# A change to a kernel

A Trainium2 kernel in Tile for eight cores. Each change is traced through the code before it is run; then its result is given, and at the end why.

## The inputs

From the reference program:

~~~python
kernel_name = 'mk_seq_postln_d1_jaxref_r8_14185c'
_drawn_inputs = setup_float32
def setup_float32(seed: int=0):
    np.random.seed(seed)
    _w = jnp.asarray
    def _L0_attn_setup():
        import jax, jax.numpy as jnp
        import numpy as np
        HIDDEN = 256
        NUM_HEADS = 16
        HEAD_SIZE = HIDDEN // NUM_HEADS
        SEQ = 256
        BATCH = 2
        def alibi_causal_bias(seq_len: int, num_heads: int) -> jnp.ndarray:
            i = jnp.arange(seq_len)[:, None]
            j = jnp.arange(seq_len)[None, :]
            dist = -(i - j).astype(jnp.float32)
            causal = jnp.where(j > i, -jnp.inf, 0.0)
            base = jnp.where(j > i, 0.0, dist) + causal
            if num_heads <= 8:
                slopes = jnp.asarray([1.0 / 2 ** k for k in range(num_heads)], jnp.float32)
            else:
                slopes = jnp.asarray([1.0 / 2 ** (k / 2) for k in range(num_heads)], jnp.float32)
            return slopes[None, :, None, None] * dist[None, None] * (j <= i)[None, None] + causal[None, None]
        key = jax.random.key(0)
        ks = jax.random.split(key, 3)
        sd = 1.0 / np.sqrt(HIDDEN)
        return {'x': jax.random.normal(ks[0], (BATCH, SEQ, HIDDEN), jnp.float32), 'Wqkv': jax.random.normal(ks[1], (HIDDEN, 3 * HIDDEN), jnp.float32) * sd, 'bqkv': jnp.zeros((3 * HIDDEN,), jnp.float32), 'Wo': jax.random.normal(ks[2], (HIDDEN, HIDDEN), jnp.float32) * sd, 'bo': jnp.zeros((HIDDEN,), jnp.float32)}
    _L0_attn_in = _L0_attn_setup()
    def _L0_ffn_setup():
        import jax, jax.numpy as jnp
        import numpy as np
        D_MODEL = 256
        D_EXPERT = 1024
        EPS = 1e-08
        def ternary_quant(w):
            scale = jnp.mean(jnp.abs(w)) + EPS
            q = jnp.clip(jnp.round(w / scale), -1.0, 1.0) * scale
            return w + jax.lax.stop_gradient(q - w)
        key = jax.random.key(0)
        k_x, k_up, k_gate, k_down = jax.random.split(key, 4)
        std_in = 1.0 / np.sqrt(D_MODEL)
        std_exp = 1.0 / np.sqrt(D_EXPERT)
        return {'x': jax.random.normal(k_x, (4, 256, D_MODEL), dtype=jnp.float32), 'W_up': jax.random.normal(k_up, (D_EXPERT, D_MODEL), dtype=jnp.float32) * std_in, 'W_gate': jax.random.normal(k_gate, (D_EXPERT, D_MODEL), dtype=jnp.float32) * std_in, 'W_down': jax.random.normal(k_down, (D_MODEL, D_EXPERT), dtype=jnp.float32) * std_exp}
    _L0_ffn_in = _L0_ffn_setup()
    _d = {'L0_attn_x': _L0_attn_in['x'], 'L0_attn_Wqkv': _L0_attn_in['Wqkv'], 'L0_attn_bqkv': _L0_attn_in['bqkv'], 'L0_attn_Wo': _L0_attn_in['Wo'], 'L0_attn_bo': _L0_attn_in['bo'], 'L0_ffn_W_up': _L0_ffn_in['W_up'], 'L0_ffn_W_gate': _L0_ffn_in['W_gate'], 'L0_ffn_W_down': _L0_ffn_in['W_down']}
    _x0 = _d['L0_attn_x']
    _d['L0_attn_x'] = jax.random.normal(jax.random.fold_in(jax.random.key(0), 1), (8, 512, 256), dtype=_x0.dtype)
    del _x0
    return _d
def setup_float32(seed=0):
    import zlib
    import numpy as np
    out = dict(_drawn_inputs(seed))
    spreads = {'L0_attn_bqkv': (0.0, 0.1), 'L0_attn_bo': (0.0, 0.1)}
    factors = {}
    for name, (base, spread) in spreads.items():
        noise = np.random.default_rng([zlib.crc32(name.encode()), seed]).standard_normal(out[name].shape)
        drawn = base * np.exp(spread * noise) if base else spread * noise
        out[name] = jnp.asarray(drawn.astype(out[name].dtype))
    for name, factor in factors.items():
        out[name] = (out[name] * factor).astype(out[name].dtype)
    return out
def setup_inputs():
    return {k: jnp.asarray(v).astype(jnp.bfloat16) for k, v in setup_float32(0).items()}
~~~

## The kernel

This version passes the check below. Lines that stand in the diff are not repeated here, as marked.

~~~python
import ml_dtypes
import numpy as np
import concourse.bass as bass
from concourse import mybir
BF = mybir.dt.bfloat16
F32 = mybir.dt.float32
I32 = mybir.dt.int32
ACT = mybir.ActivationFunctionType
ALU = mybir.AluOpType
AX = mybir.AxisListType
# ... lines 11 to 17 stand in the diff
        "L0_attn_x": (ALL8, None, None),
        "L0_ffn_W_up": (ALL8, None),
        "L0_ffn_W_gate": (ALL8, None),
        "L0_ffn_W_down": (None, ALL8),
    }
def _bf16_parts(v, n):
    parts, rest = [], np.float64(np.float32(v))
    for _ in range(n):
        p = np.float64(np.float32(rest).astype(ml_dtypes.bfloat16))
        parts.append(p)
        rest = rest - p
# ... lines 29 to 55 stand in the diff
        self.deps, self.alloc, self.frees = [d for d in deps if d], alloc, frees
        self.bank = self.start = self.end = None
def plan(ops, banks, hop=0.2, near=0.12, slack=0.05):
    free_at = {}
    pools = {c: {b: 0.0 for b in bs} for c, bs in banks.items()}
    left, order = list(ops), []
    while left:
        best = {}
        for op in left:
            if any(d.end is None for d in op.deps):
                continue
            eng0 = free_at.get(op.eng, 0.0)
            est = max([eng0] + [d.end + (near if d.eng == op.eng else hop) * (d.eng != "pe" or op.eng != "pe") for d in op.deps])
            if op.alloc:
                if not pools[op.alloc]:
                    continue
                est = max(est, min(pools[op.alloc].values()))
            best.setdefault(op.eng, []).append((est, op.prio, op))
        picks = []
        for cands in best.values():
            first = min(c[0] for c in cands)
            picks.append(min((c for c in cands if c[0] <= first + slack), key=lambda c: c[1]))
        est, _, op = min(picks, key=lambda c: (c[0], c[1]))
        if op.alloc:
            pool = pools[op.alloc]
            op.bank = min(pool, key=lambda k: pool[k])
            del pool[op.bank]
        op.start, op.end = est, est + op.cost
        free_at[op.eng] = op.end
        for a in op.frees:
            pools[a.alloc][a.bank] = op.end + hop
        left.remove(op)
        order.append(op)
    return order
def kernel(tc, ins, outs):
    nc = tc.nc
    x, wqkv, bqkv = ins["L0_attn_x"], ins["L0_attn_Wqkv"], ins["L0_attn_bqkv"]
# ... lines 93 to 105 stand in the diff
        const = ctx.enter_context(tc.tile_pool(name="const", bufs=1))
        work = ctx.enter_context(tc.tile_pool(name="work", bufs=2))
        ps = ctx.enter_context(tc.tile_pool(name="ps", bufs=1, space=bass.MemoryType.PSUM))
        flip = [0]
        def nexty():
            flip[0] ^= 1
            return "b5" if flip[0] else "b6"
        x_sb = const.tile([128, NT, D], BF, name="x_sb")
        tab = const.tile([128, 256], BF, name="tab")
        idn, tri = tab[:, 0:128], tab[:, 128:256]
        w_sb = const.tile([128, 2, 768], BF, name="w_sb")
# ... lines 117 to 129 stand in the diff
        v_sb = const.tile([128, NT, NH, 17], BF, name="v_sb")
        xT = const.tile([128, 2, 512], BF, name="xT")
        E = mybir.EngineType
        pre = ctx.enter_context(ExitStack())
        pre.enter_context(tc.manual_schedule(engines={E.PE, E.DVE, E.Activation, E.Pool, E.SP}))
        wq = wqkv[:, :].rearrange("(k p) c -> p k c", p=128)
        nc.sync.dma_start(out=x_sb[:], in_=x[0].rearrange("(t p) d -> p t d", p=128))
        nc.scalar.dma_start(out=w_sb[:, :, 0:512], in_=wq[:, :, 0:512])
# ... lines 138 to 166 stand in the diff
        nc.sync.dma_start(out=wo_sb[:], in_=wo[:, :].rearrange("(k p) c -> p k c", p=128))
        wps = ps.tile([128, 512], F32, name="wps", tag="b7")
        for _ in range(5):
            nc.tensor.matmul(wps[:], lhsT=warm[:, 0:128], rhs=warm[:], start=True, stop=True)
        for half in range(2):
            tp = ps.tile([128, 2, 256], BF, name="tp", tag=nexty())
            for kt in range(2):
                for t in range(2):
                    nc.tensor.transpose(tp[:, kt, t * 128:(t + 1) * 128], x_sb[:, 2 * half + t, kt * 128:(kt + 1) * 128], idn)
# ... lines 176 to 183 stand in the diff
        part = const.tile([128, 3], F32, name="part")
        junk = const.tile([128, 256], BF, name="junk")
        every = const.tile([1, 8, 3], F32, name="every")
        psum_s = const.tile([1, 3], F32, name="psum_s")
        tot = const.tile([128, 3], F32, name="tot")
        scl = const.tile([128, 3], F32, name="scl")
        thr = const.tile([128, 6], F32, name="thr")
        cy = const.tile([128, 2], F32, name="cy")
# ... lines 192 to 201 stand in the diff
        def weight_sums():
            for m in range(3):
                nc.scalar.activation(junk[:], wn[m], ACT.Abs, accum_out=part[:, m:m + 1])
        def weight_totals():
            p3 = ps.tile([1, 3], F32, name="p3", tag=nexty())
            nc.tensor.matmul(p3[:], lhsT=ones_col[:], rhs=part[:], start=True, stop=True)
            nc.vector.tensor_copy(psum_s[:], p3[:])
            with tc.collective(replica_groups=GROUP, shared_outs=[every[:]], sems=1) as cc:
                inc = gather(cc, 0, every[:], psum_s[:])
                spread(1, nc.gpsimd, (2, 3))
                cc.wait_inc(cc.sems[0], inc, acquire=[every[:]])
        def weight_scales():
            p24 = ps.tile([128, 24], F32, name="p24", tag=nexty())
            nc.tensor.matmul(p24[:], lhsT=ones_row[:], rhs=every[:].rearrange("p r f -> p (r f)"), start=True, stop=True)
            nc.vector.tensor_reduce(tot[:], p24[:].rearrange("p (r f) -> p f r", f=3), AX.X, ALU.add)
        def weight_thresholds():
            n = 1.0 / (1024 * 256)
            nc.vector.tensor_scalar(thr[:, 3:6], tot[:], -0.5 * n, -0.5e-8, ALU.mult, ALU.add)
            nc.vector.tensor_scalar(thr[:, 0:3], tot[:], 0.5 * n, 0.5e-8, ALU.mult, ALU.add)
            nc.vector.tensor_scalar(scl[:], tot[:], n, 1e-8, ALU.mult, ALU.add)
        def weight_quant(m):
            nc.vector.tensor_scalar(tern[:, 0, m, :], wn[m], thr[:, m:m + 1], None, ALU.is_gt)
            nc.vector.tensor_scalar(tern[:, 1, m, :], wn[m], thr[:, 3 + m:4 + m], -1.0, ALU.is_lt, ALU.mult)
        def weight_turn(o, m):
            o.tile = ps.tile([128, 256], F32, name="wt", tag="b%d" % o.bank)
# ... lines 227 to 274 stand in the diff
        flag = const.tile([1, 1], I32, name="flag")
        nc.vector.tensor_scalar(flag[:], bnd[:], 4.0 * 72.0, None, ALU.is_gt)
        weight_scales()
# ... lines 278 to 311 stand in the diff
        order = [0, 1, 2, 3]
        x1 = const.tile([128, NT, D], BF, name="x1")
        ob = const.tile([128, NT, D], BF, name="ob")
        incs, ops = {}, []
        def op(*args, **kw):
            ops.append(Op(*args, **kw))
            return ops[-1]
        def bank(o, shape, dtype, name):
            o.tile = ps.tile(shape, dtype, name=name, tag="b%d" % o.bank)
            return o.tile
        def keep_warm(o, n):
            wps = bank(o, [128, 512], F32, "wps")
            for _ in range(n):
                nc.tensor.matmul(wps[:], lhsT=warm[:, 0:128], rhs=warm[:], start=True, stop=True)
        def turned(src, name, prio, dep):
            res = work.tile([128, 2, 128], BF, name=name)
            def turn(o=None):
                pt = bank(tr, [128, 2, 128], BF, "tp2")
                for k in range(2):
                    nc.tensor.transpose(pt[:, k, :], src[:, k * 128:(k + 1) * 128], idn)
            tr = op("pe", 0.14, prio, turn, [dep], alloc="P")
            cp = op("dve", 0.2, prio, lambda: nc.vector.tensor_copy(res[:], tr.tile[:]), [tr], frees=[tr])
            return res, cp
        def norm(y_op, y_ready, res, dst, prio, last):
            st = work.tile([128, 6], F32, name="st")
            mv = work.tile([128, 2], F32, name="mv")
            ve = work.tile([128, 1], F32, name="ve")
            rs = work.tile([128, 1], F32, name="rs")
            if last:
                ready, src, fr = y_ready, (lambda: y_op.tile[:]), [y_op]
            else:
                s = work.tile([128, D], F32, name="s_res")
                ready = op("dve", 0.335, prio, lambda: nc.vector.tensor_tensor(s[:], y_op.tile[:], res, ALU.add), [y_ready], frees=[y_op])
                src, fr = (lambda: s[:]), []
            a = op("dve", 0.335, prio + 0.01, lambda: nc.vector.bn_stats(st[:], src()), [ready])
            a = op("dve", 0.08, prio + 0.02, lambda: nc.vector.bn_aggr(mv[:], st[:]), [a])
            a = op("dve", 0.07, prio + 0.03, lambda: nc.vector.tensor_scalar(ve[:], mv[:, 1:2], 1e-5, None, ALU.add), [a])
            a = op("pool", 0.51, prio + 0.04, lambda: nc.gpsimd.tensor_tensor(rs[:], ve[:], mhalf[:], ALU.pow), [a])
            return op("dve", 0.45 if last else 0.32, prio + 0.05,
                      lambda: nc.vector.tensor_scalar(dst, src(), mv[:, 0:1], rs[:], ALU.subtract, ALU.mult), [a], frees=fr)
        def post(it, o_sb, ready, prio):
            last = it == order[-1]
            y = None
            if last:
# ... lines 356 to 362 stand in the diff
                if not last:
                    bank(y, [128, D], F32, "y")
                for k in range(2):
                    nc.tensor.matmul(y.tile[:], lhsT=oT[:, k, :], rhs=wo_sb[:, k, :], start=k == 0 and not last, stop=k == 1)
            pr = op("pe", 0.27, prio(1), project, [c, y], alloc=None if last else "P")
            y = y or pr
            n1 = norm(y, pr, None if last else xb_t[it], x1[:, it, :], prio(1), last)
            if not last:
                ops[-6].deps.append(xb_op[it])
            else:
                kw = op("pe", 1.6, prio(1) + 0.9, lambda: keep_warm(kw, 6), [pr], alloc="S")
                op("pe", 0.0, prio(1) + 0.91, lambda: None, [kw], frees=[kw])
            xT1, c = turned(x1[:, it, :], "x1T", prio(2), n1)
            hs, ups = [], []
            for half in range(2):
                def up(o, half, which):
                    bank(o, [128, 512], F32, "ug"[which])
                    for e in range(4):
                        for k in range(2):
                            a = (2 * which + k) * 128
                            nc.tensor.matmul(o.tile[:, e * 128:(e + 1) * 128], lhsT=wall[:, half * 4 + e, a:a + 128], rhs=xT1[:, k, :], start=k == 0, stop=k == 1)
                q = prio(3 + (0.01 if last else 1) * half)
                u = op("pe", 0.54, q, None, [c, wall_op], alloc="P")
                g = op("pe", 0.54, q + 0.1, None, [c, wall_op, u], alloc="P")
                u.fn = lambda u=u, half=half: up(u, half, 0)
                g.fn = lambda g=g, half=half: up(g, half, 1)
                ups += [u, g]
                th = work.tile([128, 512], BF, name="th", bufs=4)
                h = work.tile([128, 512], BF, name="h", bufs=4)
                ta = op("act", 0.57, q, lambda th=th, u=u: nc.scalar.activation(th[:], u.tile[:], ACT.Tanh, scale=thr[:, 0:1]), [u])
                if last:
                    gs = work.tile([128, 512], BF, name="gs")
                    hu = work.tile([128, 512], BF, name="hub")
                    ga = op("act", 0.57, q + 0.2, lambda gs=gs, g=g: nc.scalar.activation(gs[:], g.tile[:], ACT.Copy, scale=cy[:, 1:2]), [g], frees=[g])
                    a = op("dve", 0.6, q, lambda hu=hu, th=th, u=u: nc.vector.scalar_tensor_tensor(hu[:], th[:], 1.0, u.tile[:], ALU.add, ALU.mult), [ta], frees=[u])
                    a = op("dve", 0.35, q, lambda h=h, hu=hu, gs=gs: nc.vector.tensor_tensor(h[:], hu[:], gs[:], ALU.mult), [a, ga])
                else:
                    hu = work.tile([128, 512], F32, name="hu", bufs=3)
                    a = op("dve", 0.6, q, lambda hu=hu, th=th, u=u: nc.vector.scalar_tensor_tensor(hu[:], th[:], 1.0, u.tile[:], ALU.add, ALU.mult), [ta], frees=[u])
                    a = op("dve", 0.66, q, lambda h=h, hu=hu, g=g: nc.vector.scalar_tensor_tensor(h[:], hu[:], cy[:, 1:2], g.tile[:], ALU.mult, ALU.mult), [a, g], frees=[g])
                hs.append((h, a))
            def down(half):
                if half == 0:
                    bank(y2, [128, D], F32, "y")
                    if last:
                        nc.tensor.matmul(y2.tile[:], lhsT=idn, rhs=x1[:, it, :], start=True, stop=False)
                for e in range(4):
                    nc.tensor.matmul(y2.tile[:], lhsT=hs[half][0][:, e * 128:(e + 1) * 128], rhs=wall[:, half * 4 + e, 512:768],
                                     start=half == 0 and e == 0 and not last, stop=half == 1 and e == 3)
            y2 = op("pe", 0.54, prio(5), lambda: down(0), [hs[0][1]] + ups, alloc="P")
            d1 = op("pe", 0.54, prio(6), lambda: down(1), [hs[1][1], y2])
            n2 = norm(y2, d1, None if last else x1[:, it, :], ob[:, it, :], prio(6), last)
            def send():
                if last:
                    for n in range(2):
                        incs[it, n] = gather(cc, (it, 5)[n], recv[it][64 * n:64 * n + 64], ob[64 * n:64 * n + 64, it, :])
                else:
                    incs[it] = gather(cc, it, recv[it][:], ob[:, it, :])
            op("pool", 0.1, prio(6) + 0.1, send, [n2])
        steps = [(it, t, jt) for it in order for t in range(4) for jt in range(it + 1)]
        xb_t = {it: xb[:, it, :] for it in order}
        sp = {0: None, 1: None}
        for t in (2, 3):
            sp[t] = op("dve", 1.06, -20 + t, lambda t=t: spread(t, nc.vector))
        def scales():
            nc.vector.tensor_tensor(cy[:, 0:1], thr[:, 0:1], scl[:, 1:2], ALU.mult)
            nc.vector.tensor_tensor(cy[:, 1:2], cy[:, 0:1], scl[:, 2:3], ALU.mult)
        lim = op("dve", 0.25, -18.9, weight_thresholds)
        cps = []
        for m in range(3):
            q = op("dve", 0.4, -17.5 + 0.1 * m, lambda m=m: weight_quant(m), [lim])
            tw = op("pe", 0.28, -30 + 0.1 * m, None, [q], alloc="P")
            tw.fn = lambda tw=tw, m=m: weight_turn(tw, m)
            cps.append(op("act", 0.27, -30 + 0.1 * m, lambda tw=tw, m=m: nc.scalar.copy(mine[:, m * 256:(m + 1) * 256], tw.tile[:]), [tw], frees=[tw]))
        op("dve", 0.3, -10, scales, [lim])
        wsend = op("pool", 0.1, -10, lambda: incs.__setitem__("w", gather(cc, 4, wall[:], mine[:])), cps)
        nop = op("wire", 5.8, 0, lambda: None, [wsend])
        wall_op = op("pool", 0.1, 0, lambda: cc.wait_inc(cc.sems[4], incs["w"], acquire=[wall[:]]), [nop])
        xb_op = {}
        for n, it in enumerate(order[:-1]):
            xb_op[it] = op("pool", 0.65, 4 * n + 3,
# ... lines 444 to 454 stand in the diff
            for r in range(4):
                nc.tensor.matmul(o.tile[:, 4 * t + r, :], lhsT=p[:, r * 128:(r + 1) * 128], rhs=v_sb[:, jt, 4 * t + r, :],
# ... lines 457 to 467 stand in the diff
                e = op("pool", 0.58, b, select, [e])
            first = t == 0 and jt == 0
            c = op("pe", 0.11, b, None, [e, None if first else prev], alloc="O" if first else None)
            if first:
                o = c
            c.fn = lambda o=o, p=p, k=(it, t, jt): context(o, p, *k)
            prev = c
            if t == 3 and jt == it:
                rec = work.tile([128, NH, 1], F32, name="rec")
                o_sb = work.tile([128, NH, HD], BF, name="o_sb")
                def normalise(o=o, rec=rec, o_sb=o_sb):
                    nc.vector.reciprocal(rec[:], o.tile[:, :, 16:17])
                    nc.vector.tensor_tensor(o_sb[:], o.tile[:, :, 0:16], rec[:].to_broadcast([128, NH, HD]), ALU.mult)
                nn = op("dve", 0.62, -70, normalise, [c], frees=[o])
                post(it, o_sb, nn, (lambda k: k - 60) if it == order[-1] else (lambda k, b=b: b + GAMMA * (k + 1)))
        seq = plan(ops, {"S": [0, 1, 2], "O": [7], "P": [3, 4, 5, 6]})
        main = ctx.enter_context(ExitStack())
        main.enter_context(tc.manual_schedule(engines={E.PE, E.DVE, E.Activation, E.Pool}))
        if True:
            for o in seq:
                o.fn()
            for it in order[:-1]:
                cc.wait_inc(cc.sems[it], incs[it], acquire=[recv[it][:]])
            it = order[-1]
            for n in range(2):
                cc.wait_inc(cc.sems[(it, 5)[n]], incs[it, n], acquire=[recv[it][64 * n:64 * n + 64]])
        main.close()
        late.close()
        for n, it in enumerate(order[:-1]):
            eng = nc.sync if n % 2 == 0 else nc.scalar
            eng.dma_start(out=out[:, it * 128:(it + 1) * 128, :].rearrange("r p f -> p r f"), in_=recv[it][:])
        it = order[-1]
        for n in range(2):
            a = it * 128 + 64 * n
            (nc.sync, nc.scalar)[n].dma_start(out=out[:, a:a + 64, :].rearrange("r p f -> p r f"), in_=recv[it][64 * n:64 * n + 64])
~~~

## The check

Each version is built for the chip and then run in the instruction-level simulator with its race detector on. The run must end, and the outputs must be finite and agree with the reference within bounds. A version can fail by a data race, a semaphore race, a deadlock, NaN or inf, wrong values, a read of memory that it has not written, or a refusal by the build. The simulator fills memory that was never written with NaN and refuses most reads of bytes that still belong to an earlier tile. Tile gives a tile its slot at its first write; tiles of one tag take their slots in the order in which the code first writes them, while other ready work may be reordered; a deadlock over slots is found when the kernel is built.

## Change 1, to the kernel above

~~~diff
--- before.py
+++ after.py
@@ -11,7 +11,8 @@
 ALL8 = ("core_a", "core_b", "hbm")
 GROUP = [list(range(8))]
 NH, HD, NT, D = 16, 16, 4, 256
-NMOV, MAXROW = 11, 22
+AUG, GUARD, KROWS = 96, 64, 109
+GROUPS = ((0, 4), (4, 10), (10, 16))
 GAMMA = 4
 def input_shard_spec():
     return {
@@ -29,27 +30,31 @@
     return parts
 def _aug_tables():
     pos = np.arange(512)
-    mov = np.zeros((NMOV, 512), np.float32)
-    mov[0:2] = 1.0
-    mov[2] = pos - 256
+    sub = pos % 128 // 16
+    qa = np.zeros((13, NH, 4, 128), np.float32)
+    ka = np.zeros((13, 3, 512), np.float32)
+    qg = np.zeros((28, 4, 4, 128), np.float32)
+    kg = np.zeros((28, 512), np.float32)
+    ka[0:3] = pos - 256
+    ka[3:9] = 1.0
+    for h in range(NH):
+        slope4 = 4.0 * np.float32(1.0 / 2 ** (h / 2))
+        for k, p in enumerate(_bf16_parts(slope4, 3)):
+            qa[k, h] = p
+        rest = -np.float64(slope4) * (pos - 256)
+        for k in range(3):
+            p = rest.astype(np.float32).astype(ml_dtypes.bfloat16).astype(np.float64)
+            qa[3 + k, h] = p.reshape(4, 128)
+            rest = rest - p
     for c in range(4):
-        mov[3 + c, c * 128:c * 128 + 64] = 1.0
-        mov[7 + c, c * 128 + 64:c * 128 + 128] = 1.0
-    sta = np.zeros((NMOV, 2, 4, 4, 32), np.float32)
-    for h in range(NH):
-        parts = _bf16_parts(4.0 * np.float32(1.0 / 2 ** (h / 2)), 3)
-        t, r = h // 4, h % 4
-        for k in range(3):
-            sta[1, 0, t, r, 16 + k] = parts[k]
-            sta[2, 1, t, r, 16 + k] = 1.0
-            sta[2, 0, t, r, 19 + k] = -1.0
-            sta[1, 1, t, r, 19 + k] = parts[k]
-            sta[1, 1, t, r, MAXROW + k] = 1.0
-        if t == 1:
-            for c in range(4):
-                sta[3 + c, 0, t, r, 25 + c] = -1e30
-                sta[7 + c, 1, t, r, 25 + c] = 1.0
-    return mov.astype(ml_dtypes.bfloat16), sta.reshape(NMOV, 1024)[1:].astype(ml_dtypes.bfloat16)
+        ka[9 + c] = (pos // 128 == c) & (sub >= 4)
+        qa[9 + c, 4:6, c, 0:64] = -1e30
+        for a in range(1, 8):
+            kg[7 * c + a - 1] = (pos // 128 == c) & (sub >= a)
+            qg[7 * c + a - 1, :, c, 0:16 * a] = -1e30
+    bf = lambda v: v.reshape(v.shape[0], -1).astype(ml_dtypes.bfloat16)
+    qa = qa.reshape(13, 4, 4, 4, 128).transpose(0, 1, 3, 2, 4)
+    return bf(qa), bf(ka), bf(qg.transpose(0, 2, 1, 3)), bf(kg)
 class Op:
     def __init__(self, eng, cost, prio, fn, deps=(), alloc=None, frees=()):
         self.eng, self.cost, self.prio, self.fn = eng, cost, prio, fn
@@ -93,13 +98,10 @@
     wo, bo = ins["L0_attn_Wo"], ins["L0_attn_bo"]
     wup, wgate, wdown = ins["L0_ffn_W_up"], ins["L0_ffn_W_gate"], ins["L0_ffn_W_down"]
     out = outs[0]
-    mov_np, sta_np = _aug_tables()
-    mov_d = nc.inline_tensor(mov_np, name="augmov")
-    sta_d = nc.inline_tensor(sta_np, name="augsta")
-    rm_np = np.zeros((128, 8), np.float32)
-    for r in range(4):
-        rm_np[r * 32:(r + 1) * 32, r] = 1.0
-        rm_np[r * 32:r * 32 + 16, 4 + r] = 1.0
+    qa_d, ka_d, qg_d, kg_d = [nc.inline_tensor(v, name=n) for v, n in zip(_aug_tables(), ("augq", "augk", "guardq", "guardk"))]
+    rm_np = np.zeros((128, 6), np.float32)
+    for r in range(6):
+        rm_np[r * 16:r * 16 + 16, r] = 1.0
     rm_d = nc.inline_tensor(rm_np, name="rowmask")
     from contextlib import ExitStack
     with ExitStack() as ctx:
@@ -117,13 +119,15 @@
         wu_n = const.tile([128, 256], BF, name="wu_n")
         wg_n = const.tile([128, 256], BF, name="wg_n")
         wd_n = const.tile([128, 2, 128], BF, name="wd_n")
-        mov = const.tile([128, 512], BF, name="mov")
-        sta = const.tile([128, 1024], BF, name="sta")
-        bvo = const.tile([128, 512], BF, name="bvo")
-        rm = const.tile([128, 8], F32, name="rm")
+        e0 = const.tile([128, 128], BF, name="e0")
+        bvo = const.tile([128, 1024], BF, name="bvo")
+        bcol = const.tile([128, 6], F32, name="bcol")
+        rm = const.tile([128, 6], F32, name="rm")
+        qk = const.tile([128, 3, 2, 512], BF, name="qk")
+        qbd = const.tile([128, 4, NT, 4, 128], BF, name="qbd")
+        am = const.tile([128, 3, 2], F32, name="am")
         wo_sb = const.tile([128, 2, 256], BF, name="wo_sb")
         warm = const.tile([128, 512], BF, name="warm")
-        wp = const.tile([128, 2, 32, 32], BF, name="wp")
         ones_col = const.tile([128, 1], F32, name="ones_col")
         ones_row = const.tile([1, 128], F32, name="ones_row")
         mhalf = const.tile([128, 1], F32, name="mhalf")
@@ -138,29 +142,29 @@
         nc.gpsimd.memset(idn, 1.0)
         nc.gpsimd.affine_select(idn, idn, [[-1, 128]], ALU.is_equal, 0.0, base=0, channel_multiplier=1)
         nc.vector.memset(warm[:], 0.0)
-        nc.vector.memset(sta[:], 0.0)
-        nc.vector.memset(mov[:], 0.0)
-        nc.vector.memset(wp[:, :, :, 16:32], 0.0)
+        nc.vector.memset(bvo[:], 0.0)
+        nc.vector.memset(qk[64:96, 0, 1, :], 0.0)
+        nc.vector.memset(qbd[64:96, 0], 0.0)
+        nc.vector.memset(e0[:], 0.0)
+        nc.vector.memset(e0[0:1, :], 1.0)
+        nc.vector.memset(am[:], 0.0)
         nc.vector.memset(ones_col[:], 1.0)
         nc.vector.memset(ones_row[:], 1.0)
         nc.vector.memset(mhalf[:], -0.5)
-        nc.scalar.dma_start(out=sta[1:NMOV, :], in_=sta_d[:, :])
-        nc.sync.dma_start(out=mov[0:NMOV, :], in_=mov_d[:, :])
-        nc.sync.dma_start(
-            out=sta[0:1, :].rearrange("o (a b) -> o a b", b=32)[:, :, 0:16],
-            in_=bqkv[0:512].rearrange("(o a b) -> o a b", o=1, b=16),
-        )
+        nc.sync.dma_start(out=bvo[0:1, 0:768], in_=bqkv[:].rearrange("(o d) -> o d", o=1))
+        nc.sync.dma_start(out=rm[:], in_=rm_d[:, :])
         nc.scalar.dma_start(out=w_sb[:, :, 512:768], in_=wq[:, :, 512:768])
         nc.sync.dma_start(out=wu_n[:], in_=wup[:, :])
         nc.sync.dma_start(out=wg_n[:], in_=wgate[:, :])
         nc.sync.dma_start(out=wd_n[:], in_=wdown[:, :].rearrange("(k p) e -> p k e", p=128))
-        nc.sync.dma_start(out=rm[:], in_=rm_d[:, :])
-        nc.gpsimd.memset(bvo[:], 0.0)
+        nc.scalar.dma_start(out=qk[AUG:KROWS, :, 1, :], in_=ka_d[:, :].rearrange("p (g i) -> p g i", g=3))
+        nc.scalar.dma_start(out=qk[GUARD:GUARD + 28, 0, 1, :], in_=kg_d[:, :])
+        nc.scalar.dma_start(out=qbd[AUG:KROWS].rearrange("p t a r i -> p (t a r i)"), in_=qa_d[:, :])
+        nc.scalar.dma_start(out=qbd[GUARD:GUARD + 28, 0].rearrange("p a r i -> p (a r i)"), in_=qg_d[:, :])
         nc.gpsimd.memset(v_sb[:, :, :, 16:17], 1.0)
         nc.gpsimd.memset(tri, 0.0)
         nc.gpsimd.affine_select(tri, tri, [[1, 128]], ALU.is_ge, -1e30, base=0, channel_multiplier=-1)
-        nc.gpsimd.dma_start(out=bvo[0:1, 0:256], in_=bqkv[512:768].rearrange("(o d) -> o d", o=1))
-        nc.gpsimd.dma_start(out=bvo[0:1, 256:512], in_=bo[:].rearrange("(o d) -> o d", o=1))
+        nc.gpsimd.dma_start(out=bvo[0:1, 768:1024], in_=bo[:].rearrange("(o d) -> o d", o=1))
         bob = const.tile([128, 256], BF, name="bob")
         xb = const.tile([128, NT, D], F32, name="xb")
         nc.sync.dma_start(out=bob[:], in_=bo[:].partition_broadcast(128))
@@ -176,8 +180,12 @@
             if half:
                 for _ in range(2):
                     nc.tensor.matmul(wps[:], lhsT=warm[:, 0:128], rhs=warm[:], start=True, stop=True)
-                for kt in range(2):
-                    nc.vector.tensor_copy(wp[:, kt, :, 0:16], w_sb[:, kt, 0:512].rearrange("p (a b) -> p a b", b=16))
+                bps = ps.tile([128, 6], F32, name="bps", tag="b4")
+                for g, (h0, h1) in enumerate(GROUPS):
+                    for which in range(2):
+                        n, c = 2 * g + which, which * 256
+                        nc.tensor.matmul(bps[0:16 * (h1 - h0), n:n + 1], lhsT=bvo[:, c + 16 * h0:c + 16 * h1], rhs=e0[:, 0:1], start=True, stop=True)
+                nc.vector.tensor_copy(bcol[0:96, :], bps[0:96, :])
                 nc.vector.tensor_copy(xT[:, :, 256:512], tp[:])
             else:
                 nc.scalar.copy(xT[:, :, 0:256], tp[:])
@@ -192,10 +200,8 @@
         mine = const.tile([128, 768], BF, name="mine")
         tern = const.tile([128, 2, 3, 256], BF, name="tern")
         wall = const.tile([128, 8, 768], BF, name="wall")
-        qk = const.tile([128, 4, 2, 512], BF, name="qk")
-        qbd = const.tile([128, 4, NT, 4, 128], BF, name="qbd")
-        am = const.tile([128, 4, 2], F32, name="am")
-        kT = lambda t, a, b: qk[:, t, 1, a:b]
+        group = lambda h: [g for g, (h0, h1) in enumerate(GROUPS) if h0 <= h < h1][0]
+        rows = lambda g: 16 * (GROUPS[g][1] - GROUPS[g][0])
         wn = (wu_n[:], wg_n[:], wd_n[:].rearrange("p k e -> p (k e)"))
         def gather(cc, n, dst, src):
             return cc.remote_dma_broadcast_einops(dst, src, remote_sem=cc.sems[n], repeat="R p f -> S p R f")
@@ -227,48 +233,45 @@
             for k in range(2):
                 for sgn in range(2):
                     nc.tensor.matmul(o.tile[:, k * 128:(k + 1) * 128], lhsT=tern[:, sgn, m, k * 128:(k + 1) * 128], rhs=idn, start=sgn == 0, stop=sgn == 1)
-        tags = ["b0", "b1", "b2", "b3", "b4", "b7", "b0", "b1"]
-        pqs = {}
-        def project(t):
+        def project(g):
+            n = rows(g)
             for which in range(2):
-                o = which * 512 + t * 128
-                pq = ps.tile([128, 512], F32, name="pq", tag=tags[2 * t + which])
+                pq = ps.tile([128, 512], F32, name="pq", tag=("b0", "b1", "b2", "b3", "b0", "b1")[2 * g + which])
                 for kt in range(2):
-                    a = which * 16 + t * 4
-                    nc.tensor.matmul(pq[:], lhsT=wp[:, kt, a:a + 4, :].rearrange("p a b -> p (a b)"), rhs=xT[:, kt, :], start=kt == 0, stop=False)
-                nc.tensor.matmul(pq[:], lhsT=sta[:, o:o + 128], rhs=mov[:], start=False, stop=True)
-                nc.scalar.copy(qk[:, t, which, :], pq[:])
-        def peak(t):
-            nc.vector.tensor_reduce(am[:, t, :], qk[:, t], AX.X, ALU.max, apply_absolute_value=True)
+                    a = which * 256 + 16 * GROUPS[g][0]
+                    nc.tensor.matmul(pq[0:n, :], lhsT=w_sb[:, kt, a:a + n], rhs=xT[:, kt, :], start=kt == 0, stop=kt == 1)
+                nc.scalar.activation(qk[0:n, g, which, :], pq[0:n, :], ACT.Identity, bias=bcol[0:n, 2 * g + which:2 * g + which + 1])
+        def peak(g):
+            nc.vector.tensor_reduce(am[0:rows(g), g, :], qk[0:rows(g), g], AX.X, ALU.max, apply_absolute_value=True)
         def spread(t, eng, heads=range(4)):
             for r in heads:
-                eng.tensor_scalar(qbd[:, t, :, r, :], qk[:, t, 0, :].rearrange("p (a i) -> p a i", a=NT), rm[:, r:r + 1], None, ALU.mult)
+                g = group(4 * t + r)
+                n, a = rows(g), 4 * t + r - GROUPS[g][0]
+                eng.tensor_scalar(qbd[0:n, t, :, r, :], qk[0:n, g, 0, :].rearrange("p (a i) -> p a i", a=NT), rm[0:n, a:a + 1], None, ALU.mult)
         def values(t):
             pv = ps.tile([128, 256], F32, name="pv", tag=("b2", "b3", "b4", "b7")[t])
-            nc.tensor.matmul(pv[:], lhsT=mov[:, 0:128], rhs=bvo[:, 0:256], start=True, stop=False)
+            nc.tensor.matmul(pv[:], lhsT=e0[:], rhs=bvo[:, 512:768], start=True, stop=False)
             for kt in range(2):
                 nc.tensor.matmul(pv[:], lhsT=xT[:, kt, t * 128:(t + 1) * 128], rhs=w_sb[:, kt, 512:768], start=False, stop=kt == 1)
             nc.scalar.copy(v_sb[:, t, :, 0:16], pv[:].rearrange("p (h d) -> p h d", d=16))
         project(0)
         spread(0, nc.vector)
-        weight_sums()
         project(1)
         peak(0)
         spread(1, nc.gpsimd, (0, 1))
         project(2)
         peak(1)
-        weight_totals()
-        project(3)
-        peak(2)
+        weight_sums()
         for t in range(NT):
             values(t)
-        peak(3)
-        amp = const.tile([128, 4, 1], F32, name="amp")
+        peak(2)
+        weight_totals()
+        amp = const.tile([128, 3, 1], F32, name="amp")
         nc.vector.tensor_tensor(amp[:], am[:, :, 0:1], am[:, :, 1:2], ALU.mult)
-        prod = const.tile([128, 4, 4], F32, name="prod")
-        nc.vector.tensor_tensor(prod[:], amp[:].to_broadcast([128, 4, 4]),
-                                rm[:, 4:8].rearrange("p (o r) -> p o r", o=1).to_broadcast([128, 4, 4]), ALU.mult)
-        pb = ps.tile([1, 16], F32, name="pb", tag="b5")
+        prod = const.tile([128, 3, 6], F32, name="prod")
+        nc.vector.tensor_tensor(prod[:], amp[:].to_broadcast([128, 3, 6]),
+                                rm[:].rearrange("p (o r) -> p o r", o=1).to_broadcast([128, 3, 6]), ALU.mult)
+        pb = ps.tile([1, 18], F32, name="pb", tag="b5")
         nc.tensor.matmul(pb[:], lhsT=ones_col[:], rhs=prod[:].rearrange("p t r -> p (t r)"), start=True, stop=True)
         bnd = const.tile([1, 1], F32, name="bnd")
         nc.vector.tensor_reduce(bnd[:], pb[:], AX.X, ALU.max)
@@ -278,34 +281,39 @@
         pre.close()
         unsafe = nc.values_load(flag[0:1, 0:1], min_val=0, max_val=1)
         with tc.If(unsafe > 0, preferred_fallthrough_block=False):
-            mrow = const.tile([128, 4, 32], BF, name="mrow")
+            spread(2, nc.vector)
+            spread(3, nc.vector)
+            mrow = const.tile([128, 4, KROWS], BF, name="mrow")
+            ks = const.tile([128, 4, 2, 512], BF, name="ks")
             nc.vector.memset(mrow[:], 0.0)
+            for t in range(4):
+                for half in range(2):
+                    nc.vector.tensor_copy(ks[0:KROWS, t, half, :], qk[0:KROWS, group(4 * t + 2 * half), 1, :])
             with tc.For_i(0, 4) as tv:
-                qt = work.tile([128, 512], BF, name="qt")
-                kt = work.tile([128, 512], BF, name="kt")
-                nc.vector.tensor_copy(qt[:], qk[:, bass.ds(tv, 1), 0, :].rearrange("p o i -> p (o i)"))
-                nc.vector.tensor_copy(kt[:], qk[:, bass.ds(tv, 1), 1, :].rearrange("p o i -> p (o i)"))
+                qt = work.tile([128, 2048], BF, name="qt")
+                kt = work.tile([128, 2, 512], BF, name="kt")
+                nc.vector.tensor_copy(qt[0:KROWS, :], qbd[0:KROWS, bass.ds(tv, 1)].rearrange("p o a r i -> p (o a r i)"))
+                nc.vector.tensor_copy(kt[0:KROWS], ks[0:KROWS, bass.ds(tv, 1)].rearrange("p o a i -> p (o a) i"))
                 for it in range(NT):
                     n = (it + 1) * 128
                     mx = work.tile([128, 4], F32, name="mx")
                     for r in range(4):
                         sf = ps.tile([128, 512], F32, name="sf", tag="b%d" % r)
-                        qr = work.tile([128, 128], BF, name="qr")
-                        nc.vector.tensor_scalar(qr[:], qt[:, it * 128:n], rm[:, r:r + 1], None, ALU.mult)
-                        nc.tensor.matmul(sf[:, 0:n], lhsT=qr[:], rhs=kt[:, 0:n], start=True, stop=False)
+                        a = (it * 4 + r) * 128
+                        nc.tensor.matmul(sf[:, 0:n], lhsT=qt[0:KROWS, a:a + 128], rhs=kt[0:KROWS, r // 2, 0:n], start=True, stop=False)
                         nc.tensor.matmul(sf[:, it * 128:n], lhsT=tri, rhs=idn, start=False, stop=True)
                         nc.vector.tensor_reduce(mx[:, r:r + 1], sf[:, 0:n], AX.X, ALU.max)
                     nc.vector.tensor_scalar(mx[:], mx[:], -1.0, None, ALU.mult)
                     for c in range(3):
-                        nc.vector.tensor_copy(mrow[:, :, MAXROW + c], mx[:])
+                        nc.vector.tensor_copy(mrow[:, :, AUG + 6 + c], mx[:])
                         if c < 2:
-                            nc.vector.tensor_tensor(mx[:], mx[:], mrow[:, :, MAXROW + c], ALU.subtract)
-                    mt = ps.tile([128, 128], F32, name="mt", tag=nexty())
-                    nc.tensor.matmul(mt[:], lhsT=mrow[:].rearrange("p a b -> p (a b)"), rhs=idn, start=True, stop=True)
-                    nc.vector.tensor_tensor(qt[:, it * 128:n], mt[:], qt[:, it * 128:n], ALU.add)
-                nc.vector.tensor_copy(qk[:, bass.ds(tv, 1), 0, :].rearrange("p o i -> p (o i)"), qt[:])
-            spread(0, nc.vector)
-            spread(1, nc.vector)
+                            nc.vector.tensor_tensor(mx[:], mx[:], mrow[:, :, AUG + 6 + c], ALU.subtract)
+                    mt = ps.tile([128, 512], F32, name="mt", tag=nexty())
+                    for r in range(4):
+                        nc.tensor.matmul(mt[0:KROWS, r * 128:(r + 1) * 128], lhsT=mrow[:, r, :], rhs=idn, start=True, stop=True)
+                    a = it * 512
+                    nc.vector.tensor_tensor(qt[0:KROWS, a:a + 512], mt[0:KROWS, :], qt[0:KROWS, a:a + 512], ALU.add)
+                nc.vector.tensor_copy(qbd[0:KROWS, bass.ds(tv, 1)].rearrange("p o a r i -> p (o a r i)"), qt[0:KROWS, :])
         recv = [const.tile([128, 8, D], BF, name=f"recv{it}") for it in range(NT)]
         late = ctx.enter_context(ExitStack())
         cc = late.enter_context(tc.collective(replica_groups=GROUP, shared_outs=[wall[:]] + [r[:] for r in recv], sems=6))
@@ -356,7 +364,7 @@
                 def residual():
                     bank(y, [128, D], F32, "y")
                     nc.tensor.matmul(y.tile[:], lhsT=idn, rhs=x_sb[:, it, :], start=True, stop=False)
-                    nc.tensor.matmul(y.tile[:], lhsT=mov[:, 0:128], rhs=bvo[:, 256:512], start=False, stop=False)
+                    nc.tensor.matmul(y.tile[:], lhsT=e0[:], rhs=bvo[:, 768:1024], start=False, stop=False)
                 y = op("pe", 0.27, prio(0) - 0.5, residual, [ready], alloc="P")
             oT, c = turned(o_sb[:].rearrange("p h d -> p (h d)"), "oT", prio(0), ready)
             def project(o=None):
@@ -444,11 +452,9 @@
                            lambda it=it: nc.gpsimd.tensor_tensor(xb[:, it, :], x_sb[:, it, :], bob[:], ALU.add))
         def scores(s, it, t, jt):
             bank(s, [128, 512], F32, "s")
-            mask = jt == it and t == 0
-            nc.tensor.matmul(s.tile[:], lhsT=kT(t, jt * 128, (jt + 1) * 128), rhs=qbd[:, t, it, :, :].rearrange("p r i -> p (r i)"),
-                             start=True, stop=not mask)
-            if mask:
-                nc.tensor.matmul(s.tile[:], lhsT=idn, rhs=tri.rearrange("p (o i) -> p o i", o=1).to_broadcast([128, 4, 128]), start=False, stop=True)
+            for r, n in ((0, 2), (2, 2)) if t == 2 else ((0, 4),):
+                nc.tensor.matmul(s.tile[:, r * 128:(r + n) * 128], lhsT=qk[0:KROWS, group(4 * t + r), 1, jt * 128:(jt + 1) * 128],
+                                 rhs=qbd[0:KROWS, t, it, r:r + n, :].rearrange("p r i -> p (r i)"), start=True, stop=True)
         def context(o, p, it, t, jt):
             if t == 0 and jt == 0:
                 bank(o, [128, NH, 17], F32, "o_ps")
@@ -457,11 +463,11 @@
                                  start=t == 0 and jt == 0 and r == 0, stop=t == 3 and jt == it and r == 3)
         o = None
         for b, (it, t, jt) in enumerate(steps):
-            s = op("pe", 0.53 if jt == it and t == 0 else 0.27, b - 2.2, None, [sp[t]], alloc="S")
+            s = op("pe", 0.3 if t == 2 else 0.27, b - 2.2, None, [sp[t]], alloc="S")
             s.fn = lambda s=s, k=(it, t, jt): scores(s, *k)
             p = work.tile([128, 512], BF, name="p", bufs=10)
             e = op("act", 0.49, b, lambda p=p, s=s: nc.scalar.activation(p[:], s.tile[:], ACT.Exp, scale=0.25), [s], frees=[s])
-            if jt == it and t > 0:
+            if jt == it:
                 def select(p=p):
                     pr = p[:].rearrange("p (r i) -> p r i", r=4)
                     nc.gpsimd.affine_select(pr, pr, [[0, 4], [1, 128]], ALU.is_ge, 0.0, base=0, channel_multiplier=-1)
~~~

### Trace

1. Hunks in order.
 - Constants: `AUG, GUARD, KROWS = 96, 64, 109`, with three head groups of 4, 6 and 6 heads.
 - `_aug_tables`: four tables with 13, 13, 28 and 28 rows.
 - Inline tensors; `rm` becomes [128, 6].
 - Tiles: `e0`, `bcol`, `qk` [128,3,2,512] and `am` [128,3,2]; `bvo` widens; `mov`, `sta` and `wp` go.
 - Memsets and DMAs for the new tiles.
 - `bps` on tag `b4` and a copy into `bcol`.
 - `group`, `rows`, `project`, `peak`, `spread`, `values`, and the bound.
 - The `If` branch: `ks`, a larger `qt`, `mrow` and `mt`.
 - `residual`, `scores`, and `select` on every diagonal step.

2. Tables. `qa` is reshaped to (13, t, r, a, i) and transposed to (13, t, a, r, i), which matches `"p t a r i -> p (t a r i)"`. Rows 0 to 2 give slope parts times (j-256). Rows 3 to 5 give -4·slope·(i-256) against ones. Their sum is 4·slope·(j-i), and `scale=0.25` restores the bias. Rows 6 to 8 of `qa` are zero against ones, which leaves room for the maximum. The index arithmetic closes.

3. Does the lost additive mask let Exp overflow? On a diagonal tile head 0 has slope 1, so j-i=127 would give about e^127. The guard row for a has keys with `sub >= a` and queries below 16a. A key in sub-block 7 with a query in sub-block 0 meets seven rows of -1e30, which sum to -7e30, and Exp gives 0. Inside one sub-block j-i is at most 15. Heads 4 and 5 mask across the half tile, leaving at most 63·0.25 of bias. Head 6 has slope 1/8, giving at most 15.9. Then `if jt == it:` zeroes the remaining upper triangle. This closes on those table rows.

4. Who writes the 109 contraction rows? For `qk[:, 0, 1]`, rows 0–63 come from `project(0)`. Rows 64–95 come from `nc.vector.memset(qk[64:96, 0, 1, :], 0.0)`, then the 28-row DMA covers 64–91. Rows 96–108 come from `ka_d`. Groups 1 and 2 have 96 projected rows and the same 13 rows. For `qbd`, t=0 has 64 spread rows, the memset and guard rows, and 13 augmented rows. For t=1, 2 and 3 each head spreads 96 rows. No contraction row is missing.

5. Do heads and groups agree? t=0 uses group 0 and t=1 uses group 1. At t=2, r=0 calls `group(8)`, which is 1, and r=2 calls `group(10)`, which is 2. t=3 uses group 2. In `spread`, head 9 gives a=5 and head 10 gives a=0, so `rm` columns stay in 0–5. The two `start=True` matmuls at t=2 share a bank but use columns 0–255 and 256–511. The Trainium skill's PSUM page says `first_mm` clears bits, not data, so the first half survives.

6. The bias column at half 1, run by hand. `bps` is [128,6] on `b4`.
 - g=0, which=0: M = 16·4 = 64, so the output is `bps[0:64, 0:1]`.
 - g=0, which=1: `bps[0:64, 1:2]`.
 - g=1: `bps[0:96, 2:3]` and `[0:96, 3:4]`.
 - g=2: `bps[0:96, 4:5]` and `[0:96, 5:6]`.
 The weight slice for g=2, which=1 is `bvo[:, 416:512]`, within the loaded 768.
 Operand rows are written: `bvo` by memset and DMA, `e0` by two memsets.

7. What does the copy read? `nc.vector.tensor_copy(bcol[0:96, :], bps[0:96, :])` reads all six columns on 96 partitions. Columns 0 and 1 on partitions 64–95 are 64 words that none of the six matmuls wrote. Could another matmul's quadrant effect write them? The PSUM page says clearing affects bits only and data on unnamed partitions is untouched; moreover, the g=1 and g=2 matmuls output to other columns. So no producer exists for these words.

8. Does an earlier tile on `b4` fill them? The printed code before this point uses `b7` for `wps` and `b5`/`b6` for `tp`. The `pv` tile on `b4` and the planned banks come later. The words are thus never written. Even an earlier `b4` tile would leave bytes belonging to another tile. Every schedule meets this, because the copy's range is fixed.

9. Does later code consume the stale values? The group-0 bias is `bcol[0:n, ...]` with n=64, so rows 64–95 of columns 0 and 1 are never used. The final outputs would not be contaminated, but the copy itself still reads unwritten memory. The check names such a read as a failure.

10. The remaining prologue. `am` is fully zeroed before the partial `peak` writes, so `amp` reads no gap; `prod` is [128,3,6] and `pb` [1,18] matches. `pq` uses b0, b1, b2, b3, b0, b1; reuse follows the ScalarE reads of the first pair. `values` then reuses b2, b3 and b4 after their readers, and b7 after the `wps` matmuls. `weight_sums` precedes the `part` matmul, and `weight_totals` still precedes `weight_scales`. No slot cycle appears.

11. The `If` branch. `spread(2)` and `spread(3)` write the missing `qbd` rows before the loop. `mrow` is zeroed and filled at columns 102–104, which match the ones rows of `ka`. Four matmuls fill `mt[0:109, 0:512]`, and the add reads exactly that. Later `sp[2]` and `sp[3]` rewrite rows 0–95 only, so the maximum rows survive. Each matmul output is at most 512 FP32 columns, one bank.

12. Legality and space. Engine starts are partitions 0 and 64; DMA handles 64 and 96. The GpSimd `select` works on SBUF `p`. `qk` shrinks by 2 KiB and `wp` frees 4 KiB, against 8 KiB for `ks` and 6 KiB more for the two `qt` slots. This is small against the partition, and no limit is shown to be approached.

13. Ranking. The masks, groups and fallback close. The unwritten PSUM read of step 7 is met in the prologue, before any projection uses `bcol`, and is certain on every schedule. Its data feeds nothing, so the main remaining possibility is that the simulator lets the dead NaN copy go by or reports it as NaN. The forecast is a failure as a read of never-written memory at the `bcol` copy.

Verdict before the run: it reads memory that it has not written, or goes out of bounds (chance of passing: 14 in 100).

### Result

The version read memory that it had not written, or went out of bounds.

~~~text
concourse.bass_interp.WorkerFailure: Worker process crashed during simulation: 1 (exit code 1), 2 (exit code 1), 3 (exit code 1), 4 (exit code 1), 5 (exit code 1), 6 (exit code 1), 7 (exit code 1), 8 (exit code 1)
Worker 1 raised RuntimeError: Attempt to read data for psum tensor bps_178 (id: 4) accessed memory that's partially uninitialized
(The other workers' errors are in this exception's `raised`, and on stderr.)
~~~

## Trying a fix

Step 7 found this fault: `bps_178` in the message is the `bps` tile, read by `nc.vector.tensor_copy(bcol[0:96, :], bps[0:96, :])`, and "partially uninitialized" names its 64 unwritten words. The copy has to follow the matmuls' extents: 64 rows for columns 0:2, 96 for 2:6.

~~~diff
--- before.py
+++ after.py
@@ -186,5 +186,6 @@
                         n, c = 2 * g + which, which * 256
                         nc.tensor.matmul(bps[0:16 * (h1 - h0), n:n + 1], lhsT=bvo[:, c + 16 * h0:c + 16 * h1], rhs=e0[:, 0:1], start=True, stop=True)
-                nc.vector.tensor_copy(bcol[0:96, :], bps[0:96, :])
+                nc.vector.tensor_copy(bcol[0:64, 0:2], bps[0:64, 0:2])
+                nc.vector.tensor_copy(bcol[0:96, 2:6], bps[0:96, 2:6])
                 nc.vector.tensor_copy(xT[:, :, 256:512], tp[:])
             else:
~~~

Both copies read only words that the six matmuls write, and `bcol[0:n, ...]` later reads 64 rows of columns 0:2 and 96 rows of 2:6, all written. The patch adds one Vector instruction and no space. The remaining risk is a second fault hidden behind the early stop, in masks, values or schedule; the 109 contraction rows and the diagonal guards recount cleanly, so a pass is likely. Chance of passing: 87 in 100.

The patched version passed the check.

The run confirms that splitting the copy clears the read, and that no second fault hid behind it in this check; the patched version was not run on a chip. The patch cures the fault: no copy reads the 64 unwritten words. Their counterparts in `bcol` now stay unwritten too, and `bcol[0:n, ...]` with n = 64 never takes them. It gives up no part of the change.

## Why change 1 failed

A copy may read a PSUM word only after something has written it. The rule comes from the check and the message. Before the change no tile of differing heights existed here: the bias went through `sta[:, o:o + 128]` into the projection, whose matmuls wrote all of `pq[:]`, and `nc.scalar.copy(qk[:, t, which, :], pq[:])` read just that.

On a chip the copy would pick up leftover PSUM contents, which the Trainium skill's page on PSUM says persist, into `bcol` words that no later line reads. Only the checker objects to this fault.

The trace in hindsight. The forecast was right. Steps 6 and 7 decided it and hold. Step 9 correctly kept the dead words apart from the result, and the result settles the doubt in step 13 whether the dead copy would be let go by. The patched version's pass bears out step 13's finding that masks and groups close, as far as this check reaches. It does not by itself bear out the fallback: that arm runs only when `bnd` exceeds `4.0 * 72.0`, and the printed result does not show whether the inputs took it. Step 5's assignment of heads to groups and step 3's figure for head 6 also recount: 127/8 is 15.875.

To carry over. When one copy evacuates a PSUM tile filled by several matmuls of differing heights, compare the copied partitions with each column's written partitions, even where the surplus rows are never used.
